# Causal masking of the transposed scores moved from the tensor engine to GpSimd, after the exponential

A Trainium2 kernel in raw Bass, reviewed for correctness before it was run.

## The reference

~~~python
import numpy as np
import jax
import jax.numpy as jnp
def _softmax(x, axis=-1):
    return jax.nn.softmax(x, axis=axis)
def _gelu(x):
    return jax.nn.gelu(x, approximate=True)
def _silu(x):
    return jax.nn.silu(x)
def _sigmoid(x):
    return jax.nn.sigmoid(x)
def _layernorm(x, axis=-1, eps=1e-05):
    m = jnp.mean(x, axis=axis, keepdims=True)
    v = jnp.var(x, axis=axis, keepdims=True)
    return (x - m) / jnp.sqrt(v + eps)
def _scatter_add(tgt, idx, src, axis=0):
    return tgt.at[idx].add(src)
def _segment_sum(src, seg, n):
    return jax.ops.segment_sum(src, seg, n)
kernel_name = 'mk_recurrent_d1_jaxref_r8_885042'
def setup_inputs(seed: int=0):
    np.random.seed(seed)
    _w = jnp.asarray
    def _L0_attn_setup():
        import jax, jax.numpy as jnp
        import numpy as np
        NUM_HEADS = 16
        NUM_UNITS = 128
        NEG = -2.0 ** 32 + 1.0
        EPS = 1e-08
        def _attention(x, Wq, bq, Wk, bk, Wv, bv, gamma, beta):
            B, T, C = x.shape
            H = NUM_HEADS
            U = NUM_UNITS
            dh = U // H
            Q = jax.nn.relu(x @ Wq + bq)
            K = jax.nn.relu(x @ Wk + bk)
            V = jax.nn.relu(x @ Wv + bv)
            Qh = Q.reshape(B, T, H, dh)
            Kh = K.reshape(B, T, H, dh)
            Vh = V.reshape(B, T, H, dh)
            scores = jnp.einsum('bqhd,bkhd->bhqk', Qh, Kh) / np.sqrt(dh)
            key_mask = jnp.sign(jnp.abs(jnp.sum(x, axis=-1)))
            scores = jnp.where(key_mask[:, None, None, :] == 0, NEG, scores)
            tril = jnp.tril(jnp.ones((T, T), dtype=scores.dtype))
            scores = jnp.where(tril[None, None, :, :] == 0, NEG, scores)
            attn = jax.nn.softmax(scores, axis=-1)
            query_mask = jnp.sign(jnp.abs(jnp.sum(x, axis=-1)))
            attn = attn * query_mask[:, None, :, None]
            out = jnp.einsum('bhqk,bkhd->bqhd', attn, Vh).reshape(B, T, U)
            out = out + x
            mean = jnp.mean(out, axis=-1, keepdims=True)
            var = jnp.mean((out - mean) ** 2, axis=-1, keepdims=True)
            normalized = (out - mean) / jnp.sqrt(var + EPS)
            return gamma * normalized + beta
        key = jax.random.key(seed)
        ks = jax.random.split(key, 8)
        B, T, C = (2, 256, 128)
        U = NUM_UNITS
        x = jax.random.normal(ks[0], (B, T, C), dtype=jnp.float32)
        s = 1.0 / np.sqrt(C)
        Wq = jax.random.normal(ks[1], (C, U), dtype=jnp.float32) * s
        Wk = jax.random.normal(ks[2], (C, U), dtype=jnp.float32) * s
        Wv = jax.random.normal(ks[3], (C, U), dtype=jnp.float32) * s
        bq = jnp.zeros((U,), dtype=jnp.float32)
        bk = jnp.zeros((U,), dtype=jnp.float32)
        bv = jnp.zeros((U,), dtype=jnp.float32)
        gamma = jnp.ones((U,), dtype=jnp.float32)
        beta = jnp.zeros((U,), dtype=jnp.float32)
        return {'x': x, 'Wq': Wq, 'bq': bq, 'Wk': Wk, 'bk': bk, 'Wv': Wv, 'bv': bv, 'gamma': gamma, 'beta': beta}
    _L0_attn_in = _L0_attn_setup()
    def _L0_ffn_setup():
        import jax, jax.numpy as jnp
        import numpy as np
        MICRO_BATCHES = 2
        TOP_K = 2
        NUM_EXPERTS = 8
        B, S, D = (4, 512, 128)
        H = 4 * D
        key = jax.random.key(seed)
        ks = jax.random.split(key, 8)
        s = 0.02
        return {'x': jax.random.normal(ks[0], (B, S, D), jnp.float32), 'ln_scale': jnp.ones((D,), jnp.float32), 'ln_bias': jnp.zeros((D,), jnp.float32), 'attn_w': jax.random.normal(ks[1], (D, D), jnp.float32) * s, 'attn_b': jnp.zeros((D,), jnp.float32), 'gate_w': jax.random.normal(ks[2], (NUM_EXPERTS, D), jnp.float32) * s, 'w1': jax.random.normal(ks[3], (NUM_EXPERTS, D, H), jnp.float32) * s, 'b1': jnp.zeros((NUM_EXPERTS, H), jnp.float32), 'w2': jax.random.normal(ks[4], (NUM_EXPERTS, H, D), jnp.float32) * s, 'b2': jnp.zeros((NUM_EXPERTS, D), jnp.float32), 'next_w': jax.random.normal(ks[5], (D, D), jnp.float32) * s, 'next_b': jnp.zeros((D,), jnp.float32)}
    _L0_ffn_in = _L0_ffn_setup()
    _d = {'L0_attn_x': _L0_attn_in['x'], 'L0_attn_Wq': _L0_attn_in['Wq'], 'L0_attn_bq': _L0_attn_in['bq'], 'L0_attn_Wk': _L0_attn_in['Wk'], 'L0_attn_bk': _L0_attn_in['bk'], 'L0_attn_Wv': _L0_attn_in['Wv'], 'L0_attn_bv': _L0_attn_in['bv'], 'L0_attn_gamma': _L0_attn_in['gamma'], 'L0_attn_beta': _L0_attn_in['beta'], 'L0_ffn_ln_scale': _L0_ffn_in['ln_scale'], 'L0_ffn_ln_bias': _L0_ffn_in['ln_bias'], 'L0_ffn_attn_w': _L0_ffn_in['attn_w'], 'L0_ffn_attn_b': _L0_ffn_in['attn_b'], 'L0_ffn_gate_w': _L0_ffn_in['gate_w'], 'L0_ffn_w1': _L0_ffn_in['w1'], 'L0_ffn_b1': _L0_ffn_in['b1'], 'L0_ffn_w2': _L0_ffn_in['w2'], 'L0_ffn_b2': _L0_ffn_in['b2'], 'L0_ffn_next_w': _L0_ffn_in['next_w'], 'L0_ffn_next_b': _L0_ffn_in['next_b']}
    _x0 = _d['L0_attn_x']
    _d['L0_attn_x'] = jax.random.normal(jax.random.fold_in(jax.random.key(seed), 1), (8, 512, 128), dtype=_x0.dtype)
    del _x0
    return _d
def reference(L0_attn_x, L0_attn_Wq, L0_attn_bq, L0_attn_Wk, L0_attn_bk, L0_attn_Wv, L0_attn_bv, L0_attn_gamma, L0_attn_beta, L0_ffn_ln_scale, L0_ffn_ln_bias, L0_ffn_attn_w, L0_ffn_attn_b, L0_ffn_gate_w, L0_ffn_w1, L0_ffn_b1, L0_ffn_w2, L0_ffn_b2, L0_ffn_next_w, L0_ffn_next_b):
    def _L0_attn_ref(x, Wq, bq, Wk, bk, Wv, bv, gamma, beta):
        import jax, jax.numpy as jnp
        import numpy as np
        NUM_HEADS = 16
        NUM_UNITS = 128
        NEG = -2.0 ** 32 + 1.0
        EPS = 1e-08
        def _attention(x, Wq, bq, Wk, bk, Wv, bv, gamma, beta):
            B, T, C = x.shape
            H = NUM_HEADS
            U = NUM_UNITS
            dh = U // H
            Q = jax.nn.relu(x @ Wq + bq)
            K = jax.nn.relu(x @ Wk + bk)
            V = jax.nn.relu(x @ Wv + bv)
            Qh = Q.reshape(B, T, H, dh)
            Kh = K.reshape(B, T, H, dh)
            Vh = V.reshape(B, T, H, dh)
            scores = jnp.einsum('bqhd,bkhd->bhqk', Qh, Kh) / np.sqrt(dh)
            key_mask = jnp.sign(jnp.abs(jnp.sum(x, axis=-1)))
            scores = jnp.where(key_mask[:, None, None, :] == 0, NEG, scores)
            tril = jnp.tril(jnp.ones((T, T), dtype=scores.dtype))
            scores = jnp.where(tril[None, None, :, :] == 0, NEG, scores)
            attn = jax.nn.softmax(scores, axis=-1)
            query_mask = jnp.sign(jnp.abs(jnp.sum(x, axis=-1)))
            attn = attn * query_mask[:, None, :, None]
            out = jnp.einsum('bhqk,bkhd->bqhd', attn, Vh).reshape(B, T, U)
            out = out + x
            mean = jnp.mean(out, axis=-1, keepdims=True)
            var = jnp.mean((out - mean) ** 2, axis=-1, keepdims=True)
            normalized = (out - mean) / jnp.sqrt(var + EPS)
            return gamma * normalized + beta
        return _attention(x, Wq, bq, Wk, bk, Wv, bv, gamma, beta)
    def _L0_ffn_ref(x, ln_scale, ln_bias, attn_w, attn_b, gate_w, w1, b1, w2, b2, next_w, next_b):
        import jax, jax.numpy as jnp
        import numpy as np
        MICRO_BATCHES = 2
        TOP_K = 2
        NUM_EXPERTS = 8
        B, S, D = (4, 512, 128)
        H = 4 * D
        b, s, d = x.shape
        flat = x.reshape(b * s, d)
        mu = jnp.mean(flat, axis=-1, keepdims=True)
        var = jnp.mean((flat - mu) ** 2, axis=-1, keepdims=True)
        xn = (flat - mu) * jax.lax.rsqrt(var + 1e-05) * ln_scale + ln_bias
        x_attn = xn @ attn_w.T + attn_b + flat
        logits = x_attn @ gate_w.T
        _vals, _idx = jax.lax.top_k(logits, TOP_K)
        e = w1.shape[0]
        n = b * s // (MICRO_BATCHES * e)
        xe = x_attn.reshape(MICRO_BATCHES, e, n, d)
        h = jax.nn.gelu(jnp.einsum('mend,edh->menh', xe, w1) + b1[None, :, None, :], approximate=False)
        eo = jnp.einsum('menh,ehd->mend', h, w2) + b2[None, :, None, :]
        eo = eo.reshape(b * s, d)
        out = jax.nn.gelu(eo @ next_w.T + next_b, approximate=False)
        return out.reshape(b, s, d)
    x = L0_attn_x
    xn = _layernorm(x, axis=-1)
    s = _L0_attn_ref(xn, L0_attn_Wq, L0_attn_bq, L0_attn_Wk, L0_attn_bk, L0_attn_Wv, L0_attn_bv, L0_attn_gamma, L0_attn_beta)
    g = _silu(_L0_ffn_ref(xn, L0_ffn_ln_scale, L0_ffn_ln_bias, L0_ffn_attn_w, L0_ffn_attn_b, L0_ffn_gate_w, L0_ffn_w1, L0_ffn_b1, L0_ffn_w2, L0_ffn_b2, L0_ffn_next_w, L0_ffn_next_b))
    x = x + s * g
    return x
_drawn_inputs = setup_inputs
def setup_inputs(seed=0):
    import zlib
    import numpy as np
    out = dict(_drawn_inputs(seed))
    spreads = {'L0_attn_bq': (0.0, 0.8),
     'L0_attn_bk': (0.0, 0.8),
     'L0_attn_bv': (0.0, 0.8),
     'L0_attn_gamma': (1.0, 0.6),
     'L0_attn_beta': (0.0, 0.8),
     'L0_ffn_ln_scale': (1.0, 0.6),
     'L0_ffn_ln_bias': (0.0, 0.8),
     'L0_ffn_attn_b': (0.0, 0.8),
     'L0_ffn_b1': (0.0, 0.8),
     'L0_ffn_b2': (0.0, 0.8),
     'L0_ffn_next_b': (0.0, 0.8)}
    factors = {'L0_attn_Wq': 8.0,
     'L0_attn_Wk': 8.0,
     'L0_attn_Wv': 8.0,
     'L0_ffn_attn_w': 8.0,
     'L0_ffn_w1': 8.0,
     'L0_ffn_w2': 8.0,
     'L0_ffn_next_w': 7.827}
    for name, (base, spread) in spreads.items():
        noise = np.random.default_rng([zlib.crc32(name.encode()), seed]).standard_normal(out[name].shape)
        drawn = base * np.exp(spread * noise) if base else spread * noise
        out[name] = jnp.asarray(drawn.astype(out[name].dtype))
    for name, factor in factors.items():
        out[name] = (out[name] * factor).astype(out[name].dtype)
    return out
~~~

## The kernel before

This version passed the check below.

Parts that the change does not touch are left out, as marked.

~~~python
from contextlib import ExitStack
import concourse.bass as bass
from concourse import mybir
F32 = mybir.dt.float32
BF16 = mybir.dt.bfloat16
I32 = mybir.dt.int32
ALU = mybir.AluOpType
ACT = mybir.ActivationFunctionType
AX = mybir.AxisListType
P = 128
B, T, C = 8, 512, 128
HEADS, DH = 16, 8
E, HID = 8, 512
MB = 2
NT = B * T // P
TB = T // P
STEPS = B // MB
MT = NT // MB
GROUPS = ((0, 3 * TB), (3 * TB, NT - 3 * TB))
EC = T // 2
HC = HID // P
G = 4
NG = HEADS // G
PARTS = 3
VW = DH + 1
SPLIT = PARTS * PARTS * DH
MROW = SPLIT
BIG = 2.0 ** 100
SCALE = float(DH) ** -0.5
RSQRT_SEED = 0x5F3759DF
TOP12 = -4096
class Tokens:
# ... lines 33 to 39 left out
    def settle(self):
        for sem, count in self.counts.values():
            self.eng.sem_inc(sem, -count)
        self.counts = {}
# ... lines 44 to 64 left out
def build_program(nc, ctx, x, wq, wk, wv, wattn, wnext, w1, w2, cols, rows, out):
    def sb(name, shape, dt=F32, where=ctx):
        return where.enter_context(nc.sbuf_tensor(name, shape, dt))
    def sem(name):
        return ctx.enter_context(nc.semaphore(name))
    x_tiles = x.rearrange("b (n p) c -> p (b n) c", p=P)
    out_tiles = out.rearrange("b (n p) c -> p (b n) c", p=P)
    parts_dram = nc.dram_tensor("parts_scratch", (B, 2, PARTS, DH, HEADS, T), BF16, kind="Internal").ap()
    mask_dram = nc.dram_tensor("mask_scratch", (NT, P), BF16, kind="Internal").ap()
    x_all = sb("x_all", [P, NT, C])
    xn_all = sb("xn_all", [P, NT, C])
    gate_all = sb("gate_all", [P, NT, C])
    v_all = sb("v_all", [P, NT, HEADS * VW])
    zero_all = sb("zero_all", [P, NT])
    live_all = sb("live_all", [P, NT])
    ones_b = sb("ones_b", [PARTS, T], BF16)
    ident = sb("ident", [P, P])
    ident_b = sb("ident_b", [P, P], BF16)
    causal = sb("causal", [P, P], BF16)
    causalT = sb("causalT", [P, P], BF16)
    rows_sb = sb("rows_sb", [P, 4, C])
    STACK = MROW + 1 + PARTS
    UNIT_DMAS = 16 * (PARTS + 2)
    w1_room, w2_room = sb("w1_room", [P, E * HID]), sb("w2_room", [P, E * HC * C])
    assert NG * G * T == 2 * E * HID == 2 * E * HC * C
    w1_sb = w1_room[:, :].rearrange("p (e h) -> p e h", e=E)
    w2_sb = w2_room[:, :].rearrange("p (e j d) -> p e j d", e=E, j=HC)
    qx, kx = (room[:, :].bitcast(BF16).rearrange("p (g h t) -> p g h t", g=NG, h=G) for room in (w1_room, w2_room))
    stack_in = [sem(f"stack_in{g}") for g in range(NG)]
    ones_in = sem("ones_in")
    banks = ctx.enter_context(nc.psum_tensor("banks", [P, 8, 512], F32))
    def load_queries(sp, b, g):
        for p in range(PARTS):
            src = parts_dram[bass.ds(b, 1), 0, p, :, G * g:G * g + G, :].rearrange("b d h t -> (b d) (h t)")
            rows_p = slice(PARTS * DH * p, PARTS * DH * (p + 1))
            sp.dma_start(qx[rows_p, g].rearrange("p h t -> p (h t)"),
                         src.unsqueeze(0).broadcast_to([PARTS, DH, G * T])).then_inc(stack_in[g], 16)
    def load_keys(sp, b, g):
        src = parts_dram[bass.ds(b, 1), 1, :, :, G * g:G * g + G, :].rearrange("b p d h t -> (b p d) (h t)")
        sp.dma_start(kx[0:SPLIT, g].rearrange("p h t -> p (h t)"),
                     src.unsqueeze(0).broadcast_to([PARTS, PARTS * DH, G * T])).then_inc(stack_in[g], 16)
    def load_mask(sp, b, g):
        src = mask_dram[bass.ds(b * TB, TB), :].rearrange("n t -> (n t)")
        sp.dma_start(kx[MROW:MROW + 1, g],
                     src.unsqueeze(0).unsqueeze(0).broadcast_to([1, G, T])).then_inc(stack_in[g], 16)
    with ExitStack() as one:
        def s1(name, shape, dt=F32):
            return sb(name, shape, dt, one)
        wq_sb, wk_sb, wv_sb = s1("wq_sb", [P, C]), s1("wk_sb", [P, C]), s1("wv_sb", [P, C])
        wattn_sb, wnext_sb = s1("wattn_sb", [P, C]), s1("wnext_sb", [P, C])
# ... lines 115 to 151 left out
        w_in, w_ffn_in = sem("w_in"), sem("w_ffn_in")
        blank, consts = sem("blank"), sem("consts")
        dve_self, act_self = sem("dve_self"), sem("act_self")
        xn_ready, sums_ready = sem("xn_ready"), sem("sums_ready")
# ... lines 156 to 172 left out
        def variances(link, eng, group):
            t0, n = group
            at = slice(t0, t0 + n)
            xg, tt = x_all[:, at, :], eng.tensor_tensor
            row_sum(link, tt, mean[:, at], s16[:, at, :], s8[:, at, :, :], s4[:, at, :], s2[:, at, :], xg)
            link(eng.tensor_scalar(mean[:, at], mean[:, at], 1.0 / C, None, ALU.mult))
            link(tt(cen[:, at, :], xg, mean[:, at].unsqueeze(2).broadcast_to([P, n, C]), ALU.subtract))
            link(tt(work[:, at, :], cen[:, at, :], cen[:, at, :], ALU.mult))
            v = work[:, at, :].rearrange("p n (w k) -> p n w k", k=32)
            link(tt(win[:, at, :], v[:, :, :, 0], v[:, :, :, 1], ALU.add))
            for k in range(2, 32):
                link(tt(win[:, at, :], win[:, at, :], v[:, :, :, k], ALU.add))
            link(tt(var[:, at], win[:, at, 0], win[:, at, 1], ALU.add))
            link(tt(var[:, at], var[:, at], win[:, at, 2], ALU.add))
            link(tt(var[:, at], var[:, at], win[:, at, 3], ALU.add))
            link(eng.tensor_scalar(a[:, at], var[:, at], 1.0 / C, 1e-5, ALU.mult, ALU.add))
        with nc.Block() as block:
            @block.sync
            def _(sp):
                for k, (t0, n) in enumerate(GROUPS):
                    sp.dma_start(x_all[:, t0:t0 + n, :], x_tiles[:, t0:t0 + n, :]).then_inc(x_in[k], 16)
                    if k == 0:
# ... lines 195 to 215 left out
                load_queries(sp, 0, 0)
                sp.dma_start(qx[MROW:MROW + 1].rearrange("p g h t -> p (g h) t"),
                             ones_b[0:1, :].unsqueeze(1).broadcast_to([1, HEADS, T])).then_inc(ones_in, 16)
                sp.wait_ge(w2_done, MB * STEPS)
                load_keys(sp, 0, 0)
                sp.dma_start(kx[MROW + 1:STACK].rearrange("p g h t -> p (g h) t"),
                             ones_b[:, :].unsqueeze(1).broadcast_to([PARTS, HEADS, T])).then_inc(ones_in, 16)
                sp.wait_ge(mask_out, 16)
                load_mask(sp, 0, 0)
            @block.gpsimd
            def _(pool):
                pool.memset(ident[:, :], 0.0).then_inc(blank, 1)
                pool.memset(ident_b[:, :], 0.0).then_inc(blank, 1)
                pool.memset(causal[:, :], 0.0).then_inc(blank, 1)
                pool.memset(causalT[:, :], 0.0).then_inc(blank, 1)
                pool.memset(ones_p[:, :], 1.0).then_inc(blank, 1)
                pool.memset(ones_b[:, :], 1.0).then_inc(blank, 1)
                pool.memset(bias_rows[:, :, :], 0.0).then_inc(blank, 1)
                pool.wait_ge(blank, 7)
                for t in (ident, ident_b):
                    pool.affine_select(out=t[:, :], in_=t[:, :], compare_op=ALU.not_equal, fill=1.0, base=0,
                                       pattern=[[-1, P]], channel_multiplier=1).then_inc(blank, 1)
                pool.affine_select(out=causal[:, :], in_=causal[:, :], compare_op=ALU.is_ge, fill=-BIG, base=0,
                                   pattern=[[-1, P]], channel_multiplier=1).then_inc(blank, 1)
                pool.affine_select(out=causalT[:, :], in_=causalT[:, :], compare_op=ALU.is_ge, fill=-BIG, base=0,
                                   pattern=[[1, P]], channel_multiplier=-1).then_inc(blank, 1)
                pool.memset(v_all[:, :, :], 1.0).then_inc(blank, 1)
                pool.wait_ge(blank, 12)
                pool.sem_inc(consts, 2)
                pool.sem_inc(gate_done, 1)
                chain = [0]
                def link(ins):
                    chain[0] += 1
                    ins.then_inc(pool_self, 1)
                    pool.wait_ge(pool_self, chain[0])
                pool.wait_ge(rows_in, 16)
                both = rows_sb[:, 0:2, :]
# ... lines 253 to 266 left out
                    pool.wait_ge(xaP_ready, tok.next(xaP_ready))
                    pool.tensor_tensor(xaT[:, :], xaP[:, :], xnT[:, n % 2, :], ALU.add).then_inc(xaT_ready, 1)
                def gate(tok, m, n):
                    pool.wait_ge(tah_ready, tok.next(tah_ready))
                    pool.tensor_tensor(tah[:, :], tah[:, :], gel[:, :], ALU.mult).then_inc(blank, 1)
                    pool.wait_ge(blank, 1)
                    pool.sem_inc(blank, -1)
                    pool.tensor_tensor(gate_all[:, bass.ds(m * (STEPS * TB) + n * TB, TB), :],
                                       rows3(tah), rows3(gel), ALU.add).then_inc(gate_done, 1)
                pool.sem_inc(blank, -12)
                with pool.Fori(0, MB) as m:
                    tok = Tokens(pool)
                    for n in range(STEPS):
                        attended_rows(tok, n)
                        for o in range(2):
                            pool.wait_ge(split_ready, tok.next(split_ready))
                            pool.tensor_tensor(rest[:, o, :], full[:, o, :], parts[:, o, 0, :],
                                               ALU.subtract).then_inc(rest_ready, 1)
                        if n > 0:
# ... lines 286 to 293 left out
            def _(dve):
# ... lines 295 to 300 left out
                def roots(group):
                    at = slice(group[0], group[0] + group[1])
                    a_, y_, t_, s_, sh_, sl_, r_, nr_, rem_ = (v[:, at] for v in (a, y, t, s, sh, sl, r, nr, rem))
                    rsqrt_newton(link, dve, y_, t_, a_, 3)
                    link(tt(s_, a_, y_, ALU.mult))
# ... lines 306 to 319 left out
                def quotients(m, n):
# ... lines 321 to 328 left out
                    for in0, by, in1, op, dst in (
# ... lines 330 to 332 left out
                        for k in range(TB):
                            at = m * MT + TB * n + k
                            ins = dve.scalar_tensor_tensor(out=dst[:, k, :], in0=in0[:, k, :], scalar=by[:, at:at + 1],
                                                           in1=in1[:, k, :], op0=ALU.mult, op1=op)
                        link(ins)
                    dve.sem_inc(xn_ready, 1)
                    dve.sem_inc(keep_ready, 1)
                def second_roots(group):
                    at = slice(group[0], group[0] + group[1])
                    link(dve.tensor_scalar(v2[:, at], var[:, at], 1.0 / C, None, ALU.mult))
                    link(tt(v2[:, at], v2[:, at], r[:, at], ALU.mult))
                    link(tt(v2[:, at], v2[:, at], r[:, at], ALU.mult))
                    link(dve.tensor_scalar(v2[:, at], v2[:, at], 1e-5, None, ALU.add))
                    rsqrt_newton(link, dve, y2[:, at], t[:, at], v2[:, at], 3)
                def sums(m, n):
                    tiles = slice(m * MT + TB * n, m * MT + TB * n + TB)
# ... lines 349 to 374 left out
                link(dve.tensor_scalar(live_all[:, :], zero_all[:, :], -1.0, 1.0, ALU.mult, ALU.add))
                dve.tensor_scalar(mask_b[:, :], zero_all[:, :], -BIG, None, ALU.mult).then_inc(mask_ready, 1)
            @block.scalar
            def _(act):
# ... lines 379 to 413 left out
                with act.Fori(0, MB) as m:
                    tok = Tokens(act)
                    for n in range(STEPS):
# ... lines 417 to 423 left out
                        at = bass.ds(m * (STEPS * TB) + n * TB, TB)
                        act.activation(v_all[:, at, :].rearrange("p n (h w) -> p n h w", w=VW)[:, :, :, 0:DH],
                                       banks[:, VB, :].rearrange("p (n h d) -> p n h d", n=TB, d=DH),
                                       ACT.Relu).then_inc(vb_free, 1)
# ... lines 428 to 454 left out
            def _(pe):
                mm = pe.matmul
                pe.wait_ge(w_in, 16 * 6)
                pe.wait_ge(consts, 2)
# ... lines 459 to 467 left out
                def attn_product(tok):
                    pe.wait_ge(xlT_ready, tok.next(xlT_ready))
                    mm(banks[:, XB, :], wattn_sb[:, :], xlT[:, :], start=True, stop=True).then_inc(xa_done, 1)
                tok = Tokens(pe)
                normed(tok, 0)
# ... lines 473 to 475 left out
                with pe.Fori(0, MB) as m:
                    tok = Tokens(pe)
                    def bias_first(row):
                        return mm(banks[:, VB, :], ones_p[:, :],
                                  bias_rows[:, row:row + 1, :].broadcast_to([P, TB, C]), start=True, stop=False)
                    def next_product():
                        pe.wait_ge(eoT_ready, tok.next(eoT_ready))
                        bias_first(1).then_inc(w2_done, 1)
                        for k in range(TB):
                            ins = mm(banks[:, VB, P * k:P * k + P], eoT[:, P * k:P * k + P], wnext_sb[:, :],
                                     start=False, stop=(k == TB - 1))
                        ins.then_inc(next_done, 1)
                    for n in range(STEPS):
                        xT = xnT[:, n % 2, :]
                        pe.wait_ge(xnT_ready, tok.next(xnT_ready))
                        mm(banks[:, QB, :], wq_sb[:, :], xT, start=True, stop=True).then_inc(q_done, 1)
                        mm(banks[:, KB, :], wk_sb[:, :], xT, start=True, stop=True).then_inc(k_done, 1)
                        pe.wait_ge(vb_free, tok.next(vb_free))
                        if n == 0:
                            pe.wait_ge(bias_ready, 1)
                        bias_first(0)
                        for k in range(TB):
                            ins = mm(banks[:, VB, P * k:P * k + P], xT[:, P * k:P * k + P], wv_sb[:, :],
                                     start=False, stop=(k == TB - 1))
                        ins.then_inc(v_done, 1)
                        pe.wait_ge(xaT_ready, tok.next(xaT_ready))
                        if n == 0:
                            pe.wait_ge(w_ffn_in, 32)
                        for h in range(2):
# ... lines 505 to 507 left out
                            for j in range(HC):
                                ins = mm(banks[:, bank + j // 2, EC * (j % 2):EC * (j % 2) + EC],
                                         w1_sb[:, 2 * n + h, P * j:P * j + P], xaT[:, EC * h:EC * h + EC],
                                         start=True, stop=True)
                                if h == 0 and j == 0:
                                    ins.then_inc(norm_free, 1)
                                if j % 2 == 1:
                                    ins.then_inc(h_done, 1)
                        for h in range(2):
                            pe.wait_ge(hid_ready, tok.next(hid_ready))
                            for j in range(HC):
                                ins = mm(banks[:, XB, EC * h:EC * h + EC], w2_sb[:, 2 * n + h, j, :],
                                         hid[:, h, j, :], start=(j == 0), stop=(j == HC - 1))
                                if h == 0 and j == 0:
                                    ins.then_inc(w1_done, 1)
                        ins.then_inc(eo_done, 1)
# ... lines 524 to 530 left out
                pe.transpose(banks[:, TRX, :].bitcast(BF16)[0:NT, 0:P], mask_b[:, :],
                             ident_b[:, :]).then_inc(maskT_done, 1)
    with ExitStack() as two:
        def s2b(name, shape, dt=F32):
            return sb(name, shape, dt, two)
        SCHUNKS = ([(3, (h,)) for h in range(G)] + [(2, (h,)) for h in range(G)]
                   + [(1, (0, 1)), (1, (2, 3)), (0, (0, 1)), (0, (2, 3))])
        KCHUNKS = [(TB - 1 - q, heads) for q, heads in SCHUNKS]
        NCH, RING = len(SCHUNKS), 3
        assert NCH % RING == 0
        PT0 = [sum(G * (T - P * i) for i in range(k)) for k in range(TB + 1)]
        vg = s2b("vg", [P, NG, TB, G * VW])
        pt = s2b("pt", [P, PT0[TB]])
        mx = s2b("mx", [P, 2, G, TB])
        mneg = s2b("mneg", [P, 2, G * TB])
# ... lines 546 to 557 left out
        aggr = s2b("aggr2", [P, TB, 2])
        bits = s2b("bits", [P, TB])
        S0, ST0, OT, MISC = 0, RING, 2 * RING, 2 * RING + 1
        slot_free = [sem(f"slot_free{g}") for g in range(NG)]
        mrow_in = [sem("mrow_in0"), sem("mrow_in1")]
        s_done, s_free = sem("s_done"), sem("s_free")
        mparts_ready, mt_done, mT_ready, misc_free = (sem(n) for n in (
            "mparts_ready", "mt_done", "mT_ready", "misc_free"))
        st_done, exp_done, p_free = sem("st_done"), sem("exp_done"), sem("p_free")
        ot_done, ots_ready, otr_done = sem("ot_done"), sem("ots_ready"), sem("otr_done")
        dve_self, act_self, pool_self = sem("dve_self2"), sem("act_self2"), sem("pool_self2")
        mx_ready, stats_ready, res_free, out_ready, out_stored, out_free = (sem(n) for n in (
            "mx_ready", "stats_ready", "res_free", "out_ready", "out_stored", "out_free"))
        with nc.Block() as block:
            @block.sync
            def _(sp):
                def maxima(tok, g):
                    sp.wait_ge(mT_ready, tok.next(mT_ready))
                    sp.dma_start(qx[MROW + 1:STACK, g].rearrange("p h (n t) -> p (h n) t", t=P),
                                 mT[:, g % 2, :]).then_inc(mrow_in[g % 2], 16)
                def batch(b, first, last):
                    tok = Tokens(sp)
                    for g in range(NG):
                        if not (last and g == NG - 1):
                            maxima(tok, (g + 1) % NG)
                        if g > 0 and not last:
                            sp.wait_ge(slot_free[g - 1], tok.next(slot_free[g - 1]))
                            load_queries(sp, b + 1, g - 1)
                            load_keys(sp, b + 1, g - 1)
                            load_mask(sp, b + 1, g - 1)
                        if g == 0 and not first:
                            sp.wait_ge(slot_free[NG - 1], tok.next(slot_free[NG - 1]))
                            load_queries(sp, b, NG - 1)
                            load_keys(sp, b, NG - 1)
                            load_mask(sp, b, NG - 1)
                        if g == 3 and not first:
                            store(tok, b - 1)
                    if last:
                        store(tok, b)
                    tok.settle()
# ... lines 598 to 606 left out
                tok = Tokens(sp)
                maxima(tok, 0)
                tok.settle()
                batch(0, True, False)
                with sp.Fori(1, B - 1) as b:
                    batch(b, False, False)
                batch(B - 1, False, True)
            @block.gpsimd
            def _(pool):
                pool.sem_inc(out_free, 1)
                tt = pool.tensor_tensor
                def link(ins):
                    ins.then_inc(pool_self, 1)
                    pool.wait_ge(pool_self, 1)
                    pool.sem_inc(pool_self, -1)
                def maxima(tok, u):
                    pool.wait_ge(mx_ready, tok.next(mx_ready))
                    part = [mparts[:, u % 2, p] for p in range(PARTS)]
                    link(pool.tensor_scalar(mneg[:, 0], mx[:, u % 2].rearrange("p h n -> p (h n)"), -1.0, None, ALU.mult))
                    link(pool.tensor_copy(part[0], mneg[:, 0]))
                    link(tt(mneg[:, 1], mneg[:, 0], part[0], ALU.subtract))
                    link(pool.tensor_copy(part[1], mneg[:, 1]))
                    tt(part[2], mneg[:, 1], part[1], ALU.subtract).then_inc(mparts_ready, 1)
                def values_in(b, g):
                    pool.tensor_copy(vg[:, g], v_all[:, bass.ds(b * TB, TB), G * VW * g:G * VW * (g + 1)])
                def normalise(tok):
                    var, y = seed[:, 0], seed[:, 1]
                    pool.wait_ge(stats_ready, tok.next(stats_ready))
                    for _ in range(3):
                        link(tt(newton[:, :], y, y, ALU.mult))
                        link(tt(newton[:, :], newton[:, :], var, ALU.mult))
                        link(pool.tensor_scalar(newton[:, :], newton[:, :], -0.5, 1.5, ALU.mult, ALU.add))
                        link(tt(y, y, newton[:, :], ALU.mult))
# ... lines 640 to 642 left out
                def mix_out(tok, b):
                    at = bass.ds(b * TB, TB)
                    link(tt(mix[:, 0], mix[:, 1], half[:, 0:1, :].broadcast_to([P, TB, C]), ALU.mult))
                    link(tt(mix[:, 1], mix[:, 0], half[:, 1:2, :].broadcast_to([P, TB, C]), ALU.add))
                    link(tt(mix[:, 0], mix[:, 1], gate_all[:, at, :], ALU.mult))
                    pool.wait_ge(out_free, tok.next(out_free))
                    tt(mixed[:, :, :], mix[:, 0], x_all[:, at, :], ALU.add).then_inc(out_ready, 1)
                def batch(b, first, last):
                    tok = Tokens(pool)
                    for g in range(NG):
                        if not (last and g >= NG - 2):
                            maxima(tok, g + 2)
                        if g == 0 and not first:
                            values_in(b, NG - 1)
                        if g > 0 and not last:
                            values_in(b + 1, g - 1)
                        if g == 1 and not first:
                            normalise(tok)
                        if g == 2 and not first:
                            mix_out(tok, b - 1)
                    if last:
                        normalise(tok)
                        mix_out(tok, b)
                    tok.settle()
                for g in range(NG):
                    values_in(0, g)
                tok = Tokens(pool)
                for u in range(2):
                    maxima(tok, u)
                tok.settle()
                batch(0, True, False)
                with pool.Fori(1, B - 1) as b:
                    batch(b, False, False)
                batch(B - 1, False, True)
            @block.vector
            def _(dve):
# ... lines 679 to 686 left out
                tt = dve.tensor_tensor
                def chunk(tok, u, c):
                    q, heads = SCHUNKS[c]
                    w = P * (q + 1)
# ... lines 691 to 700 left out
                def attended(tok, b, g):
# ... lines 702 to 708 left out
                    dve.sem_inc(misc_free, 1)
                def batch_stats(tok, b, piece):
                    if piece == 0:
                        dve.wait_ge(res_free, tok.next(res_free))
                        link(tt(res[:, :, :], att[:, :, :], xn_all[:, bass.ds(b * TB, TB), :], ALU.add))
                    if piece == 1:
                        for k in range(TB):
                            ins = dve.bn_stats(stats[:, k, :], res[:, k, :])
                        link(ins)
                    if piece == 2:
                        for k in range(TB):
                            ins = dve.bn_aggr(aggr[:, k, :], stats[:, k, :])
                        link(ins)
                    if piece == 3:
                        link(dve.tensor_scalar(seed[:, 0], aggr[:, :, 1], 1e-8, None, ALU.add))
                        rsqrt_newton(link, dve, seed[:, 1], bits[:, :], seed[:, 0], 0)
                        dve.sem_inc(stats_ready, 1)
                def batch(b, first, last):
                    tok = Tokens(dve)
                    for g in range(NG):
                        for c in range(NCH):
                            if not (last and g >= NG - 2):
                                chunk(tok, g + 2, c)
                            if c == 7 and g > 0:
                                attended(tok, b, g - 1)
                            if not first:
                                if (g, c) == (0, 7):
                                    attended(tok, b - 1, NG - 1)
                                for piece, at in enumerate(((0, 8), (0, 11), (1, 2), (1, 4))):
                                    if (g, c) == at:
                                        batch_stats(tok, b - 1, piece)
                    if last:
                        attended(tok, b, NG - 1)
                        for piece in range(4):
                            batch_stats(tok, b, piece)
                    unlink()
                    tok.settle()
                link(dve.tensor_scalar(half[:, :, :], rows_sb[:, 2:4, :], 0.5, None, ALU.mult))
# ... lines 747 to 751 left out
                for u in range(2):
                    for c in range(NCH):
                        chunk(tok, u, c)
                unlink()
                tok.settle()
                batch(0, True, False)
                with dve.Fori(1, B - 1) as b:
                    batch(b, False, False)
                batch(B - 1, False, True)
            @block.scalar
            def _(act):
                def maxima(tok, u):
                    act.wait_ge(mt_done, tok.next(mt_done))
                    act.activation(mT[:, u % 2, :], banks[:, MISC, :].bitcast(BF16)[0:PARTS * G * TB, 0:P],
# ... lines 766 to 772 left out
                def weights(k, h0, nh):
                    n = T - P * k
                    return pt[:, PT0[k] + h0 * n:PT0[k] + (h0 + nh) * n]
                def batch(b, first, last):
                    tok = Tokens(act)
                    for g in range(NG):
                        for j, (k, heads) in enumerate(KCHUNKS):
                            act.wait_ge(st_done, tok.next(st_done))
                            if heads[0] == 0 and k < TB - 1:
                                act.wait_ge(p_free, tok.next(p_free))
                            act.activation(weights(k, heads[0], len(heads)),
                                           banks[:, ST0 + j % RING, 0:(T - P * k) * len(heads)],
                                           ACT.Exp, scale=SCALE).then_inc(exp_done, 1)
                            if j == 2 and not (first and g == 0):
                                output(tok)
                            if j == 3 and not (last and g == NG - 1):
                                maxima(tok, g + 1)
                    if last:
                        output(tok)
                    tok.settle()
                act.sem_inc(exp_done, RING)
                act.sem_inc(p_free, 3)
                tok = Tokens(act)
                maxima(tok, 0)
                tok.settle()
                batch(0, True, False)
                with act.Fori(1, B - 1) as b:
                    batch(b, False, False)
                batch(B - 1, False, True)
            @block.tensor
            def _(pe):
                mm = pe.matmul
                def chunk(tok, u, c):
                    q, heads = SCHUNKS[c]
                    g, w = u % NG, P * (q + 1)
                    pe.wait_ge(s_free, tok.next(s_free))
                    for i, h in enumerate(heads):
                        o = banks[:, S0 + c % RING, w * i:w * i + w]
                        mm(o, qx[0:MROW + 1, g, h, P * q:P * q + P], kx[0:MROW + 1, g, h, 0:w], start=True, stop=False)
                        ins = mm(o[:, w - P:w], ident_b[:, :], causal[:, :], start=False, stop=True)
                    ins.then_inc(s_done, 1)
                def maxima(tok, u):
                    pe.wait_ge(mparts_ready, tok.next(mparts_ready))
                    pe.wait_ge(misc_free, tok.next(misc_free))
                    pe.transpose(banks[:, MISC, :].bitcast(BF16)[0:PARTS * G * TB, 0:P],
                                 mparts[:, u % 2].rearrange("p a b -> p (a b)"), ident_b[:, :]).then_inc(mt_done, 1)
                def keys(tok, g, j, behind):
                    k, heads = KCHUNKS[j]
                    n = T - P * k
                    pe.wait_ge(exp_done, tok.next(exp_done))
                    for i, h in enumerate(heads):
                        o = banks[:, ST0 + j % RING, n * i:n * i + n]
                        ins = mm(o, kx[0:STACK, g, h, P * k:P * k + P], qx[0:STACK, g, h, P * k:T],
                                 start=True, stop=False)
                        if j == 3 and i == 0 and behind:
                            ins.then_inc(slot_free[(g - 1) % NG], 1)
                        ins = mm(o[:, 0:P], ident_b[:, :], causalT[:, :], start=False, stop=True)
                    ins.then_inc(st_done, 1)
                def values(g, k):
                    n = T - P * k
                    for h in range(G):
                        ins = mm(banks[32 * h:32 * h + VW, OT, P * k:T], vg[:, g, k, VW * h:VW * h + VW],
                                 pt[:, PT0[k] + h * n:PT0[k] + h * n + n], start=(k == 0), stop=(k == TB - 1),
                                 skip_group_check=True)
                    ins.then_inc(ot_done if k == TB - 1 else p_free, 1)
                def outputs(tok):
                    pe.wait_ge(ots_ready, tok.next(ots_ready))
                    pe.wait_ge(misc_free, tok.next(misc_free))
                    for k in range(TB):
                        ins = pe.transpose(banks[:, MISC, P * k:P * k + P], ots[:, P * k:P * k + P], ident[:, :])
                    ins.then_inc(otr_done, 1)
                def batch(b, first, last):
                    tok = Tokens(pe)
                    for g in range(NG):
                        ahead = not (last and g >= NG - 2)
                        behind = not (first and g == 0)
                        prev = (g - 1) % NG
                        pe.wait_ge(mrow_in[g % 2], tok.next(mrow_in[g % 2], 16))
                        for j in range(NCH):
                            keys(tok, g, j, behind)
                            if behind and j in (0, 2):
                                values(prev, 2 + j // 2)
                            if j == 6:
                                values(g, 0)
                            if j == 10:
                                values(g, 1)
                            for c in ((), (0,), (1,), (2, 3))[j] if j < 4 else (j,):
                                if not ahead:
                                    break
                                if c == 0:
                                    pe.wait_ge(stack_in[(g + 2) % NG], tok.next(stack_in[(g + 2) % NG], UNIT_DMAS))
                                chunk(tok, g + 2, c)
                            if j == 3 and not (last and g == NG - 1):
                                maxima(tok, g + 1)
                            if j == 7 and behind:
                                outputs(tok)
                    if last:
                        pe.wait_ge(exp_done, tok.next(exp_done, RING))
                        values(NG - 1, TB - 2)
                        values(NG - 1, TB - 1)
                        outputs(tok)
                    tok.settle()
                pe.wait_ge(ones_in, 32)
                tok = Tokens(pe)
                for u in range(2):
                    pe.wait_ge(stack_in[u], tok.next(stack_in[u], UNIT_DMAS))
                    for c in range(NCH):
                        chunk(tok, u, c)
                        if (u, c) == (1, 5):
                            maxima(tok, 0)
                tok.settle()
                batch(0, True, False)
                with pe.Fori(1, B - 1) as b:
                    batch(b, False, False)
                batch(B - 1, False, True)
_COLS = ["L0_attn_bq", "L0_attn_bk", "L0_ffn_ln_scale", "L0_ffn_ln_bias", "L0_ffn_attn_b"]
_ROWS = ["L0_attn_bv", "L0_ffn_next_b", "L0_attn_gamma", "L0_attn_beta"]
def kernel(**inputs):
# ... lines 891 to 902 left out
    }
    nc = bacc.Bacc("TRN2", target_bir_lowering=False, num_devices=1)
    maps, args = {}, []
    for name, v in arrays.items():
        v = np.ascontiguousarray(v)
        maps[f"in_{name}_dram"] = v
        args.append(nc.dram_tensor(f"in_{name}_dram", v.shape, mybir.dt.from_np(v.dtype), kind="ExternalInput").ap())
    args.append(nc.dram_tensor("out_0_dram", (B, T, C), F32, kind="ExternalOutput").ap())
# ... lines 911 to 914 left out
~~~

## The change

The second phase used to add a causal term to each diagonal score block with an extra matmul before the exponential. This version drops that matmul and the `causalT` constant. GpSimd instead zeroes the future-key entries of each diagonal block of `pt` with `affine_select` after the exponential. Two new semaphores, `weights_ready` and `masked`, carry the handover from tensor engine to GpSimd and back, and the value products, output copy, output transposes and slot release move later to leave time for it.

~~~diff
--- before.py
+++ after.py
@@ -80,9 +80,8 @@
     ones_b = sb("ones_b", [PARTS, T], BF16)
     ident = sb("ident", [P, P])
     ident_b = sb("ident_b", [P, P], BF16)
     causal = sb("causal", [P, P], BF16)
-    causalT = sb("causalT", [P, P], BF16)
     rows_sb = sb("rows_sb", [P, 4, C])
     STACK = MROW + 1 + PARTS
     UNIT_DMAS = 16 * (PARTS + 2)
     w1_room, w2_room = sb("w1_room", [P, E * HID]), sb("w2_room", [P, E * HC * C])
@@ -226,22 +225,19 @@
             def _(pool):
                 pool.memset(ident[:, :], 0.0).then_inc(blank, 1)
                 pool.memset(ident_b[:, :], 0.0).then_inc(blank, 1)
                 pool.memset(causal[:, :], 0.0).then_inc(blank, 1)
-                pool.memset(causalT[:, :], 0.0).then_inc(blank, 1)
                 pool.memset(ones_p[:, :], 1.0).then_inc(blank, 1)
                 pool.memset(ones_b[:, :], 1.0).then_inc(blank, 1)
                 pool.memset(bias_rows[:, :, :], 0.0).then_inc(blank, 1)
-                pool.wait_ge(blank, 7)
+                pool.wait_ge(blank, 6)
                 for t in (ident, ident_b):
                     pool.affine_select(out=t[:, :], in_=t[:, :], compare_op=ALU.not_equal, fill=1.0, base=0,
                                        pattern=[[-1, P]], channel_multiplier=1).then_inc(blank, 1)
                 pool.affine_select(out=causal[:, :], in_=causal[:, :], compare_op=ALU.is_ge, fill=-BIG, base=0,
                                    pattern=[[-1, P]], channel_multiplier=1).then_inc(blank, 1)
-                pool.affine_select(out=causalT[:, :], in_=causalT[:, :], compare_op=ALU.is_ge, fill=-BIG, base=0,
-                                   pattern=[[1, P]], channel_multiplier=-1).then_inc(blank, 1)
                 pool.memset(v_all[:, :, :], 1.0).then_inc(blank, 1)
-                pool.wait_ge(blank, 12)
+                pool.wait_ge(blank, 10)
                 pool.sem_inc(consts, 2)
                 pool.sem_inc(gate_done, 1)
                 chain = [0]
                 def link(ins):
@@ -272,9 +268,9 @@
                     pool.wait_ge(blank, 1)
                     pool.sem_inc(blank, -1)
                     pool.tensor_tensor(gate_all[:, bass.ds(m * (STEPS * TB) + n * TB, TB), :],
                                        rows3(tah), rows3(gel), ALU.add).then_inc(gate_done, 1)
-                pool.sem_inc(blank, -12)
+                pool.sem_inc(blank, -10)
                 with pool.Fori(0, MB) as m:
                     tok = Tokens(pool)
                     for n in range(STEPS):
                         attended_rows(tok, n)
@@ -563,8 +559,9 @@
         s_done, s_free = sem("s_done"), sem("s_free")
         mparts_ready, mt_done, mT_ready, misc_free = (sem(n) for n in (
             "mparts_ready", "mt_done", "mT_ready", "misc_free"))
         st_done, exp_done, p_free = sem("st_done"), sem("exp_done"), sem("p_free")
+        weights_ready, masked = sem("weights_ready"), sem("masked")
         ot_done, ots_ready, otr_done = sem("ot_done"), sem("ots_ready"), sem("otr_done")
         dve_self, act_self, pool_self = sem("dve_self2"), sem("act_self2"), sem("pool_self2")
         mx_ready, stats_ready, res_free, out_ready, out_stored, out_free = (sem(n) for n in (
             "mx_ready", "stats_ready", "res_free", "out_ready", "out_stored", "out_free"))
@@ -626,8 +623,14 @@
                     link(pool.tensor_copy(part[0], mneg[:, 0]))
                     link(tt(mneg[:, 1], mneg[:, 0], part[0], ALU.subtract))
                     link(pool.tensor_copy(part[1], mneg[:, 1]))
                     tt(part[2], mneg[:, 1], part[1], ALU.subtract).then_inc(mparts_ready, 1)
+                def causal_weights(tok, k):
+                    n = T - P * k
+                    pool.wait_ge(weights_ready, tok.next(weights_ready))
+                    w = pt[:, PT0[k]:PT0[k + 1]].rearrange("p (h t) -> p h t", h=G)[:, :, 0:P]
+                    pool.affine_select(out=w, in_=w, compare_op=ALU.is_ge, fill=0.0, base=0,
+                                       pattern=[[0, G], [1, P]], channel_multiplier=-1).then_inc(masked, 1)
                 def values_in(b, g):
                     pool.tensor_copy(vg[:, g], v_all[:, bass.ds(b * TB, TB), G * VW * g:G * VW * (g + 1)])
                 def normalise(tok):
                     var, y = seed[:, 0], seed[:, 1]
@@ -649,19 +652,26 @@
                     tt(mixed[:, :, :], mix[:, 0], x_all[:, at, :], ALU.add).then_inc(out_ready, 1)
                 def batch(b, first, last):
                     tok = Tokens(pool)
                     for g in range(NG):
-                        if not (last and g >= NG - 2):
-                            maxima(tok, g + 2)
+                        if not (first and g == 0):
+                            causal_weights(tok, 2)
+                            causal_weights(tok, 3)
+                        causal_weights(tok, 0)
                         if g == 0 and not first:
                             values_in(b, NG - 1)
                         if g > 0 and not last:
                             values_in(b + 1, g - 1)
+                        causal_weights(tok, 1)
+                        if not (last and g >= NG - 2):
+                            maxima(tok, g + 2)
                         if g == 1 and not first:
                             normalise(tok)
                         if g == 2 and not first:
                             mix_out(tok, b - 1)
                     if last:
+                        causal_weights(tok, 2)
+                        causal_weights(tok, 3)
                         normalise(tok)
                         mix_out(tok, b)
                     tok.settle()
                 for g in range(NG):
@@ -728,14 +738,14 @@
                     for g in range(NG):
                         for c in range(NCH):
                             if not (last and g >= NG - 2):
                                 chunk(tok, g + 2, c)
-                            if c == 7 and g > 0:
+                            if c == 9 and g > 0:
                                 attended(tok, b, g - 1)
                             if not first:
-                                if (g, c) == (0, 7):
+                                if (g, c) == (0, 9):
                                     attended(tok, b - 1, NG - 1)
-                                for piece, at in enumerate(((0, 8), (0, 11), (1, 2), (1, 4))):
+                                for piece, at in enumerate(((0, 10), (0, 11), (1, 2), (1, 4))):
                                     if (g, c) == at:
                                         batch_stats(tok, b - 1, piece)
                     if last:
                         attended(tok, b, NG - 1)
@@ -782,9 +792,9 @@
                                 act.wait_ge(p_free, tok.next(p_free))
                             act.activation(weights(k, heads[0], len(heads)),
                                            banks[:, ST0 + j % RING, 0:(T - P * k) * len(heads)],
                                            ACT.Exp, scale=SCALE).then_inc(exp_done, 1)
-                            if j == 2 and not (first and g == 0):
+                            if j == 6 and not (first and g == 0):
                                 output(tok)
                             if j == 3 and not (last and g == NG - 1):
                                 maxima(tok, g + 1)
                     if last:
@@ -801,15 +811,18 @@
                 batch(B - 1, False, True)
             @block.tensor
             def _(pe):
                 mm = pe.matmul
-                def chunk(tok, u, c):
+                def chunk(tok, u, c, behind=False):
                     q, heads = SCHUNKS[c]
                     g, w = u % NG, P * (q + 1)
                     pe.wait_ge(s_free, tok.next(s_free))
                     for i, h in enumerate(heads):
                         o = banks[:, S0 + c % RING, w * i:w * i + w]
-                        mm(o, qx[0:MROW + 1, g, h, P * q:P * q + P], kx[0:MROW + 1, g, h, 0:w], start=True, stop=False)
+                        ins = mm(o, qx[0:MROW + 1, g, h, P * q:P * q + P], kx[0:MROW + 1, g, h, 0:w],
+                                 start=True, stop=False)
+                        if c == 2 and i == 0 and behind:
+                            ins.then_inc(slot_free[(u - 3) % NG], 1)
                         ins = mm(o[:, w - P:w], ident_b[:, :], causal[:, :], start=False, stop=True)
                     ins.then_inc(s_done, 1)
                 def maxima(tok, u):
                     pe.wait_ge(mparts_ready, tok.next(mparts_ready))
@@ -819,18 +832,18 @@
                 def keys(tok, g, j, behind):
                     k, heads = KCHUNKS[j]
                     n = T - P * k
                     pe.wait_ge(exp_done, tok.next(exp_done))
+                    if j in (6, 10) or (j in (0, 2) and behind):
+                        pe.sem_inc(weights_ready, 1)
                     for i, h in enumerate(heads):
                         o = banks[:, ST0 + j % RING, n * i:n * i + n]
                         ins = mm(o, kx[0:STACK, g, h, P * k:P * k + P], qx[0:STACK, g, h, P * k:T],
-                                 start=True, stop=False)
-                        if j == 3 and i == 0 and behind:
-                            ins.then_inc(slot_free[(g - 1) % NG], 1)
-                        ins = mm(o[:, 0:P], ident_b[:, :], causalT[:, :], start=False, stop=True)
+                                 start=True, stop=True)
                     ins.then_inc(st_done, 1)
-                def values(g, k):
+                def values(tok, g, k):
                     n = T - P * k
+                    pe.wait_ge(masked, tok.next(masked))
                     for h in range(G):
                         ins = mm(banks[32 * h:32 * h + VW, OT, P * k:T], vg[:, g, k, VW * h:VW * h + VW],
                                  pt[:, PT0[k] + h * n:PT0[k] + h * n + n], start=(k == 0), stop=(k == TB - 1),
                                  skip_group_check=True)
@@ -849,28 +862,27 @@
                         prev = (g - 1) % NG
                         pe.wait_ge(mrow_in[g % 2], tok.next(mrow_in[g % 2], 16))
                         for j in range(NCH):
                             keys(tok, g, j, behind)
-                            if behind and j in (0, 2):
-                                values(prev, 2 + j // 2)
-                            if j == 6:
-                                values(g, 0)
+                            if behind and j in (1, 3, 5):
+                                values(tok, prev, 1 + j // 2)
                             if j == 10:
-                                values(g, 1)
+                                values(tok, g, 0)
                             for c in ((), (0,), (1,), (2, 3))[j] if j < 4 else (j,):
                                 if not ahead:
                                     break
                                 if c == 0:
                                     pe.wait_ge(stack_in[(g + 2) % NG], tok.next(stack_in[(g + 2) % NG], UNIT_DMAS))
-                                chunk(tok, g + 2, c)
+                                chunk(tok, g + 2, c, behind)
                             if j == 3 and not (last and g == NG - 1):
                                 maxima(tok, g + 1)
-                            if j == 7 and behind:
+                            if j == 9 and behind:
                                 outputs(tok)
                     if last:
                         pe.wait_ge(exp_done, tok.next(exp_done, RING))
-                        values(NG - 1, TB - 2)
-                        values(NG - 1, TB - 1)
+                        pe.sem_inc(weights_ready, 2)
+                        for k in range(1, TB):
+                            values(tok, NG - 1, k)
                         outputs(tok)
                     tok.settle()
                 pe.wait_ge(ones_in, 32)
                 tok = Tokens(pe)
~~~

## The check

The check is the build for the chip, then a run in the instruction-level simulator with its race detector on. The run must end, and the outputs must be finite and agree with the reference within bounds. The ways it can end:

A. it passes
B. a data race: two accesses to the same memory (SBUF, PSUM or DRAM) that nothing orders, a PSUM bank conflict among them
C. a semaphore race: a wait that different increments can meet, or an increment or clear that is not ordered with a wait and can change what the wait sees
D. deadlock or hang: instructions wait on each other for ever, whether the build finds the cycle, the simulator stops, or the run times out
E. NaN or inf turns up in an output or on the way
F. wrong values: finite, but they differ from the reference by more than the check allows
G. a read of memory that was never written or still holds another tile's data, or an access out of bounds
H. the build refuses the kernel: no space, an operand or instruction that the hardware rules do not allow, or a check of the builder such as low-precision accumulation
I. the chip stops the program with an error

## The review, before the run

**Constants.** `blank` now gets six memsets, three selects and the `v_all` memset. Waits of 6 and 10 and `sem_inc(blank, -10)` agree.

**Mask geometry.** `pattern=[[0, G], [1, P]], channel_multiplier=-1` keeps t − p ≥ 0. The view takes the first P columns of each head, which is the diagonal block. Safe.

**`weights_ready`.** `exp_done` starts at 3, so `keys` at chunk j follows the exponentials up to j − 3.
- The increments at j = 6 and 10, and at 0 and 2 of the next unit, cover k = 0, 1, 2, 3 in the order GpSimd consumes them.
- Increments per batch are 14, 16 and 18 (first, middle, last), and the waits are the same.

**`masked`.** GpSimd gives 14, 16 and 18; the tensor engine waits 13, 16 and 19. One increment is carried between batches and used by `values(tok, prev, 1)` at j = 1. Balanced.

**`pt` reuse.** `p_free` still comes in order k = 0, 1, 2. Region 3 is protected because `keys` 10 follows `values(prev, 3)` at j = 5. Safe.

**OT bank.** `output` now follows exponential 6. `values(g, 0)` at j = 10 follows exponential 7, so the read precedes the new `start`. Safe.

**MISC and `slot_free`.** `outputs` at j = 9 matches `attended` at c = 9. The slot release on chunk 2 follows the last keys of the previous unit. The releases lost in the last batch have no waiter.

**Deadlock.** Each wait points to earlier work. GpSimd issues `causal_weights(tok, 0)` before `maxima`, so `values(g, 0)` does not wait on a later chunk. No cycle found.

**`vg` reuse is doubtful.** `values_in(b + 1, g - 1)` now follows `causal_weights(tok, 0)` rather than `maxima`.
- Its release is `pe.sem_inc(weights_ready, 1)` at j = 6, issued after the `values(prev, 3)` matmuls of j = 5.
- The Trainium skill's PSUM page says a sequencer-only increment does not mean earlier engine instructions have completed.
- The waits in between cover only exponential 3 and chunk 2's `s_free`. `ot_done` is consumed by `output` after exponential 6, which is too late to help.
- A strict race detector can therefore report the write of `vg[:, prev]` against that matmul's read.

**Range of the exponential: least trusted.** The row maximum subtracted through the `MROW + 1:STACK` rows is still taken over causal keys only, since `chunk` keeps its `causal` matmul. `keys` no longer pushes future keys to −2^100, so `ACT.Exp` sees s − m for keys outside the maximum, and nothing bounds it by 0.
- The weights are scaled by 8, so pre-activations of Q and K have a spread of about 8 before ReLU. A rectified 8-wide query has norm near 16.
- The difference of two scores for one query then has standard deviation about 16 · 4.67 · √2 · 0.354 ≈ 37.
- For query 0 the maximum is one key's score, and 127 future keys share its diagonal block. fp32 exp overflows near 88.7, about 2.4 deviations, so roughly one percent of those pairs exceed it.
- With 128 batch-head pairs, well over a hundred entries overflow in row 0 alone, and the next rows add more. The first unit, with four heads, very likely holds some.

The old −BIG term made these entries exp of a huge negative number, which is 0. Now ACT writes inf into `pt`. `affine_select` replaces rather than multiplies, so the final output could still be finite and right. A simulator that demands finite instruction results would stop at the exponential in the first batch, before the first `values_in` of unit 1 where the race could appear.

Clamping s − m before the exponential or taking the maximum over the whole diagonal block would bound the range, provided no valid weight underflows.

Chances: A 18, B 20, C 2, D 3, E 52, F 2, G 1, H 1, I 1.

Forecast: E.

## The result

The version produced NaN or inf.

~~~text
NonfiniteError: dt.float32@banks_set+1536:[[4096, 128], [1, 512]]_acted has 4 nonfinite elements, 0.006103515625%
~~~

## Why

**The fault.** `keys` used to add the causal term before the exponential: `ins = mm(o[:, 0:P], ident_b[:, :], causalT[:, :], start=False, stop=True)`. That put −2^100 on every future key of a diagonal block, and exp of it was 0. The change deletes this matmul and ends the product with `start=True, stop=True`. The mask now comes only after ACT has run `ACT.Exp, scale=SCALE`.

The row maximum did not change with it. `chunk` still adds `causal` to its last 128 columns, so the maximum subtracted through rows `MROW + 1:STACK` covers causal keys only. Allowed entries therefore stay at about 0 or below after the subtraction. Future keys have no upper bound, and fp32 exp overflows above about 88.7. With `SCALE` at 0.354, a raw score about 251 above the causal maximum is enough.

**Reading the message.** A row of `banks` has 8 × 512 = 4096 elements, so offset 1536 is bank 3, which is `ST0`. Chunks with `j % RING` of 0 use it: j = 0, 3, 6 and 9. Their widths are 512, 512, 384 and 2 × 256 = 512, so the `[1, 512]` operand fits j = 0, 3 or 9. Four of 128 × 512 elements are 0.0061 percent, as printed. The suffix `_acted` fits the result of the activation on that operand.

Phase one, whose only edit is the removal of a constant, is not a likely source. In bank 3 the only values that the change alters are the future-key entries of the diagonal blocks, where the key's partition is greater than the query's column. The four entries most probably lie there.

**Why the new mask does not help.** `causal_weights` waits for `weights_ready`, which the tensor engine raises only after a wait on `exp_done`. `affine_select` thus always comes after the exponential whose result was refused. Putting 0 over the entries later cannot undo that.

**Repair.** None is shown. The smallest that the code supports is to bring the term back in `keys`, using constants that still exist. Give the first product `stop=False` and follow it with `ins = mm(o[:, 0:P], causal[:, :], ident_b[:, :], start=False, stop=True)` (not run). A matmul computes lhsT.T @ rhs, so this adds the transpose of `causal`, which holds the same values as the old `causalT`. It needs no buffer and no change to the `blank` counts. It removes the cause, because future keys again reach exp as a huge negative number. It also makes `causal_weights`, `weights_ready` and `masked` redundant for the masking, so returning to the earlier version, which passed, is the cleaner form.

Taking the maximum over the whole diagonal block is not a cure. An entry that overflowed lies more than 88.7 above its query's causal maximum. Subtracting it instead would leave that query's best valid weight below about 3e-39, which is subnormal or zero. The causal maximum covers the earlier key blocks too, so no weight from them is larger, and the sum of weights is made of such values.

Keeping the late mask would need an upper bound on s − m before the exponential, such as a clamp at 0 (not run).

Nothing in this message points to the moved `values_in`, the later `outputs`, the `slot_free` release on chunk 2 or the `blank` counts.

**Not settled.** The message does not say which batch, unit or chunk failed, nor whether the values are inf or NaN; overflow points to inf. It also does not show whether the doubtful order between `values_in` and the `values` matmuls would be reported in a run that got further.

## On a chip

Probably only the checker objects to the overflow (the doubtful `vg` order is a separate matter): by the code, `values` waits on `masked`, so `affine_select` has put 0.0 over the future entries before any matmul reads `pt`, and the sum of weights is formed from the masked data. The Trainium skill's ScalarE page describes saturation for large inputs and +Inf for a +Inf input to exp, and mentions no fault for either. That `affine_select` discards a non-finite element cleanly on silicon is not stated in anything shown.

## The review in hindsight

The review named both the cause and the letter. The deciding step was to compare the two score passes: the maximum "is still taken over causal keys only, since `chunk` keeps its `causal` matmul", while `keys` "no longer pushes future keys to −2^100". It then put numbers on the gap from the weight factors and found that overflow was likely. It also saw that a run can be refused at the exponential although the final output might be right.

One weak point is in the closing advice. It offers "taking the maximum over the whole diagonal block" with the proviso "provided no valid weight underflows". The review's own arithmetic had already answered that proviso: a future score that overflows past the causal maximum is more than 88.7 above it. Subtracting that score would push the query's valid weights below the normal fp32 range.

The statement that the first unit very likely fails is neither confirmed nor denied by the message.

## What to carry to other kernels

When a mask moves from before a nonlinear function to after it, check the range of the values that the function now sees unmasked. In a softmax, ask over which set the subtracted maximum is taken: entries outside that set are not bounded by it, and exp can overflow on them. A later overwrite may repair the final output, but a simulator that checks the result of an activation for finiteness stops at the exponential. Work out the overflow distance from the scale of the inputs, and do not cure it with a wider maximum if valid weights would then underflow.
